# A change to a kernel

A Trainium2 kernel in raw Bass for eight cores. Each change is traced through the code before it is run; then its result is given, and at the end why.

## The inputs

From the reference program:

~~~python
kernel_name = 'mk_rec_standalone_d1_rec_r8_442ca6'
~~~

The reference program's inputs, by name, type and shape, before any split over the cores:

~~~text
r_input_ids: int32 [2048, 64]
L0_rec_item_emb: float32 [25001, 64]
L0_rec_pos_emb: float32 [64, 64]
L0_rec_ln1_g: float32 [2, 64]
L0_rec_ln1_b: float32 [2, 64]
L0_rec_Wq: float32 [2, 64, 64]
L0_rec_bq: float32 [2, 64]
L0_rec_Wk: float32 [2, 64, 64]
L0_rec_bk: float32 [2, 64]
L0_rec_Wv: float32 [2, 64, 64]
L0_rec_bv: float32 [2, 64]
L0_rec_ln2_g: float32 [2, 64]
L0_rec_ln2_b: float32 [2, 64]
L0_rec_W1: float32 [2, 64, 64]
L0_rec_b1: float32 [2, 64]
L0_rec_W2: float32 [2, 64, 64]
L0_rec_b2: float32 [2, 64]
L0_rec_lnf_g: float32 [64]
L0_rec_lnf_b: float32 [64]
L0_rec_out_item_emb: float32 [25000, 64]
~~~

## The kernel

This version passes the check below. Parts that the changes do not touch are left out, as marked.

~~~python
from contextlib import ExitStack
import concourse.bass as bass
from concourse import mybir
F32 = mybir.dt.float32
BF16 = mybir.dt.bfloat16
I32 = mybir.dt.int32
ALU = mybir.AluOpType
ACT = mybir.ActivationFunctionType
AX = mybir.AxisListType.X
P = 128
CORES = 8
LANES = 4
WIDE = 2
TILES = 8
PAIRS = TILES // 2
EPS = 1e-3
SEED = float(0x5F3759DF + 0xCB0000)
MASKED = -(2.0 ** 100)
class Steps:
    def __init__(self, sem, names):
        self.sem = sem
        self.per_pass = len(names)
        self.index = {name: i + 1 for i, name in enumerate(names)}
        assert len(self.index) == len(names)
    def at(self, n, *name):
        return n * self.per_pass + self.index[name]
    def start(self, n):
        return n * self.per_pass
def each(*names):
    return [(name, v) for name in names for v in range(WIDE)]
CHAIN = ("sum", "diff", "m2", "spread", "var64", "seed", "half", "times", "newton", "e1", "e2", "poly", "rstd")
def norm_steps(k):
    return [(name + k,) for name in CHAIN]
def recommender(nc, ids, item_emb, pos_emb, wqT, wkT, wv, w1, w2, cols, rows, out_emb, const, out):
    B, S = ids.shape
    NI, D = item_emb.shape
    NO = out_emb.shape[0]
    MASK_ID = NI - 1
    assert S == 64 and D == 64 and B % P == 0
    BATCH = 16 * LANES
    PASSES = B // BATCH
    T = B * S // P
    GROUPS = B // P
    TQ = T // P if T >= P else 1
    TR = min(T, P)
    HALF = NO // 2
    NSL = 500
    SLICES = NO // NSL
    STORES = GROUPS * SLICES // 2
    SBUFS = 7
    PG = P // BATCH
    SEQS = LANES * PASSES
    PER = 1
    LAG = 4
    RAWS = 4
    EL = 4
    PIECE = 4 * EL
    CHUNK = P * PIECE
    RAW_LOADS = -(-NO // CHUNK)
    ROUNDS = [(k, e) for k in range(RAW_LOADS) for e in range(2) if e == 0 or (k + 1) * CHUNK <= NO]
    assert HALF % NSL == 0 and (NO % CHUNK) % (2 * EL) == 0 and (NO % CHUNK) // (2 * EL) <= P
    ctx = ExitStack()
    with ctx:
        def sem(name):
            return ctx.enter_context(nc.semaphore(name))
        hid = ctx.enter_context(nc.sbuf_tensor("s_hid", [P, B], F32))
        embT = ctx.enter_context(nc.sbuf_tensor("s_embT", [P, HALF], F32))
        outs_all = ctx.enter_context(nc.sbuf_tensor("s_outs", [P, SBUFS * 2 * NSL], F32))
# ... lines 69 to 71 left out
        def sb(name, shape, dt=F32):
            return ph1.enter_context(nc.sbuf_tensor("s_" + name, shape, dt))
        ident = sb("ident", [P, P])
# ... lines 75 to 82 left out
        bd = {k: sb("bd_" + k, [P, P]) for k in ("m", "w1", "w2", "w1b", "w2b")}
        bdv = sb("bdv", [P, P])
        bdg = sb("bdg", [P, 2])
# ... lines 86 to 88 left out
        LT = sb("LT", [P, LANES, 32])
# ... lines 90 to 94 left out
        bv3 = sb("bv3", [P, PAIRS * P], BF16)
# ... lines 96 to 98 left out
        last_i = sb("last_i", [P, PASSES], I32)
        last_all = sb("last_all", [P, PASSES])
        LN = range(LANES)
        GR = range(LANES // WIDE)
        work = sb("work", [P, 14, 512])
        def slot(i):
            return work[:, i, :]
        def tiles(i):
            return work[:, i, :].rearrange("p (t f) -> p t f", f=D)
        tokens = sb("tokens", [P, SEQS, TILES, D])
        def SEQ(n, u):
            return tokens[:, n * LANES + u]
        G = [slot(v) for v in range(WIDE)]
        XN = [tiles(i) for i in (2, 3, 10, 11)]
        KT = [slot(i) for i in (4, 5, 8, 9)]
        QT = [slot(i) for i in (6, 7, 12, 13)]
        BLK = [sb(f"BLK{v}", [P, TILES, P]) for v in range(WIDE)]
        VG = sb("VG", [P, LANES, PAIRS, P])
        RES = [VG[:, u].rearrange("p x f -> p (x f)") for u in LN]
        S2 = sb("S2", [P, 2 * LANES, 512])
        S2T = [S2[:, u, :] for u in LN]
        S2Nb = sb("S2Nb", [P, WIDE, 512])
        def S2N(u, n):
            spare = u < WIDE and n % 2
            return (S2Nb[:, u, :] if spare else S2[:, LANES + u, :]).rearrange("p (t f) -> p t f", f=D)
# ... lines 124 to 132 left out
        GP = PG * D
# ... lines 134 to 141 left out
        st = {k: sb("st_" + k, [P, LANES, TILES]) for k in
              ("max", "den", "rden", "rq", "qs", "qsr", "qtok", "qrow")}
        kflag = [sb(f"kflag{g}", [P, LANES, 32]) for g in GR]
        kflagT = [sb(f"kflagT{g}", [P, P], BF16) for g in GR]
        XLM = sb("XLM", [P, D])
# ... lines 147 to 155 left out
        G2B = sb("G2B", [P, LANES, 32])
# ... lines 157 to 160 left out
        P2T = sb("P2T", [P, PAIRS, P])
        A2 = sb("A2", [P, D])
        X2a = rhat
        X2 = ph1.enter_context(nc.sbuf_tensor("s_X2", [P, PASSES, D], F32))
        pl = [ph1.enter_context(nc.psum_tensor(f"pl{u}", [P, 512], F32)) for u in LN]
        pr = ph1.enter_context(nc.psum_tensor("pr", [P, 512], F32))
        pm = ph1.enter_context(nc.psum_tensor("pm", [P, 512], F32))
        po = [ph1.enter_context(nc.psum_tensor(f"po{i}", [P, 512], F32)) for i in range(2)]
        AT_Q, AT_XL, AT_T, AT_G = P, P + WIDE * TILES, 2 * P, 3 * P
# ... lines 170 to 193 left out
        dve_g = [sem(f"dve_g{g}") for g in GR]
        act_g = [sem(f"act_g{g}") for g in GR]
        pe_g = [sem(f"pe_g{g}") for g in GR]
        dve_row = sem("dve_row")
        act_row = sem("act_row")
        pe_row = sem("pe_row")
        dve_steps = (each("cen1", "hat1") + [("qs",), ("qsr",), ("qtok",)] + [("qrow", k) for k in range(4)]
                     + [(name, v) for v in range(WIDE) for name in ("max", "shift")]
                     + [(name, v) for v in range(WIDE) for name in ("den", "rden", "rq", "prob")]
                     + each("res1", "bn2") + each("cen2", "hat2", "seq2") + [("last", 0), ("last", 1)])
        act_steps = (each("keyT", "qT") + [("kflagT",)] + each("g")
                     + each("v", "exp") + [(h, v) for v in range(WIDE) for h in ("pA", "pB")] + each("yT", "hT", "s2N"))
        pe_steps = each("keyT", "hatT") + [("kflagT",)] + each("g", "v") + [("qs",)] + each("s", "pT", "pv", "xtok", "yT", "h", "o", "s2N")
        DZ = [Steps(dve_z[g], norm_steps("") + [("kflag",)]) for g in GR]
        DY = [Steps(dve_y[g], norm_steps("")) for g in GR]
        DL = [Steps(dve_g[g], dve_steps) for g in GR]
        AL = [Steps(act_g[g], act_steps) for g in GR]
        PL = [Steps(pe_g[g], pe_steps) for g in GR]
        DR = Steps(dve_row, [("now",), ("kept",), ("xlm",), ("abn",)] + norm_steps("_a")
# ... lines 213 to 215 left out
        AR = Steps(act_row, [("qT",), ("exp",), ("a2T",)])
        PR = Steps(pe_row, [("xl",), ("qT",), ("g2",), ("s2",), ("flag",), ("p2T",), ("a2",), ("a2T",), ("o2",)])
# ... lines 218 to 222 left out
        DE = Steps(dve_end, end_steps)
        AE = Steps(act_end, [("yT",), ("hT",), ("fin",)])
        PE = Steps(pe_end, [("yT",), ("h",), ("o",), ("z",), ("fin",)])
# ... lines 226 to 229 left out
        LAST = PASSES - 1
        EARLY = 2 * 19
# ... lines 232 to 235 left out
            home.append((b, used[b]))
        ids_tiles = ids.rearrange("b s -> (b s)").rearrange("(q r p) -> r q p", r=TR, p=P)
        ids_rows = ids.rearrange("b s -> (b s)").rearrange("(c x a p) -> c a x p", x=PAIRS, a=2, p=P)
        ids_last = ids.rearrange("(n u t s) j -> u s t n j", u=LANES, t=TILES, s=2)
        def bc(ap, w=D):
            return ap.unsqueeze(2).broadcast_to([ap.shape[0], ap.shape[1], w])
        zeros = [bd["m"], bd["w1"], bd["w2"], bdv, bdg, bd["w1b"], bd["w2b"], last_i, G2B, bv3, BLK[0], BLK[1], P2T,
                 kflag[0], kflag[1], LT, X2]
        CLEARED = len(zeros) + 1
        CLEARED_ALL = CLEARED + 2 * LANES
        LOADS = 20 + 2 * LANES
        CW = [("ident", ident), ("maskid", maskid), ("later", later), ("ksel", ksel), ("rsel", rsel), ("other", other),
              ("abrow", abrow), ("ab01", ab01)]
        SET_ACT = 5
        SET_IDX, SET_KEPT = 8, 9
        SET_DVE = SET_KEPT + 2 + 3 + 7 + 3 + 2
        FILL_FIRST = 4
        def setup_sp(sp):
            sp.dma_start(ids_in[0:TR], ids_tiles[:, 0], allow_slow_non_contiguous=True).then_inc(ids_loaded, 16)
            sp.dma_start(fill_row[:], item_emb[NI - 1:NI].broadcast_to([P, D])).then_inc(fill_in, 16)
            sp.dma_start(pos[0:S, :], pos_emb).then_inc(pos_in[0], 16)
# ... lines 257 to 267 left out
            for dst, src in plain[:2]:
                sp.dma_start(dst, src, allow_slow_non_contiguous=True).then_inc(loaded, 16)
            for dst, src in plain[2:]:
                sp.dma_start(dst, src, allow_slow_non_contiguous=True).then_inc(loaded, 16)
            sp.wait_ge(cleared, CLEARED)
            for dst, src in into:
# ... lines 274 to 279 left out
        def emb_parts(load):
            left_over = NO - load * CHUNK
            return (P, PIECE) if left_over >= CHUNK else (left_over // (2 * EL), 2 * EL)
        def load_raw(act, load):
            n, items = emb_parts(load)
            if load >= RAWS:
                act.wait_ge(turned, ROUNDS.index((load - RAWS, 1)) + 1)
            act.dma_start(raw[load % RAWS][0:n, 0:items, :].rearrange("p a f -> p (a f)"),
                          out_emb[load * CHUNK:load * CHUNK + n * items].rearrange("(p a) f -> p (a f)", a=items)).then_inc(raw_in[load % RAWS], 16)
        def table_pe(pe, rounds):
            for r in rounds:
                load, e = ROUNDS[r]
                n, items = emb_parts(load)
                pe.wait_ge(raw_in[load % RAWS], 16 * (load // RAWS + 1))
                if r >= len(po):
                    pe.wait_ge(emb_put, r - len(po) + 1)
                for a in range(EL):
                    at = 2 * EL * e + 2 * a
                    m = nc.tensor.transpose(po[r % 2][:, a * P:a * P + n],
                                            raw[load % RAWS][0:n, at:at + 2, :].rearrange("p a f -> p (a f)"), ident[0:n, 0:n])
                m.then_inc(turned, 1)
        def table_act(act, rounds):
            for r in rounds:
                load, e = ROUNDS[r]
                n, items = emb_parts(load)
                at = load * CHUNK // 2
                act.wait_ge(turned, r + 1)
                nc.scalar.activation(embT[:, at:at + n * items // 2].rearrange("q (p a) -> q p a", a=items // 2)[:, :, EL * e:EL * e + EL],
                                     po[r % 2][:, :].rearrange("q (a p) -> q p a", a=EL)[:, 0:n, :], ACT.Copy).then_inc(emb_put, 1)
                if e == 1 and load + RAWS < RAW_LOADS:
                    load_raw(act, load + RAWS)
        def setup_act(act):
            act.dma_start(ident[:], const[:, 0:P]).then_inc(ident_in, 16)
            act.dma_start(cstage[:, 0:const.shape[1]], const[:, :]).then_inc(const_in, 16)
            act.wait_ge(set_pe, 2 + 4)
            nc.scalar.activation(bd["m"][0:D, 0:D], pr[0:D, 0:D], ACT.Copy, scale=0.125).then_inc(set_act, 1)
            nc.scalar.activation(bd["m"][D:P, D:P], pr[D:P, 0:D], ACT.Copy, scale=0.125).then_inc(set_act, 1)
            nc.scalar.activation(m2dup[:, 0:D], pr[0:D, 64:128], ACT.Copy, scale=0.125).then_inc(set_act, 1)
            nc.scalar.activation(m2dup[:, D:P], pr[0:D, 64:128], ACT.Copy, scale=0.125).then_inc(set_act, 1)
            nc.scalar.activation(cbias[:, :], pr[:, 128:130], ACT.Copy, scale=0.125).then_inc(set_act, 1)
        def setup_pool(pool):
            for t in zeros:
                nc.gpsimd.memset(t[:], 0).then_inc(cleared, 1)
            nc.gpsimd.memset(ones_b[:], 1.0).then_inc(cleared, 1)
            pool.wait_ge(cleared, CLEARED)
            for ab in range(2):
                for u in LN:
                    nc.gpsimd.memset(G2B[ab * D:ab * D + D, u, 16 + ab:17 + ab], 1.0).then_inc(cleared, 1)
            pool.wait_ge(cleared, CLEARED_ALL)
            pool.wait_ge(set_dve, SET_KEPT)
            for h in range(2):
                pool.wait_ge(pos_in[h], 16)
        def setup_pe(pe):
            pe.wait_ge(set_dve, 7)
            pe.wait_ge(ident_in, 16)
            nc.tensor.transpose(pl[0][:, 0:TR], idf[0:TR], ident[0:TR, 0:TR]).then_inc(set_pe, 1)
            nc.tensor.transpose(pl[1][:, 0:TR], idn[0:TR], ident[0:TR, 0:TR]).then_inc(set_pe, 1)
            pe.wait_ge(loaded, 16 * LOADS)
            nc.tensor.matmul(pr[:, 0:D], wq_d[:, 0, :], wk_s[:, 0, 0:D], start=True, stop=True).then_inc(set_pe, 1)
            nc.tensor.matmul(pr[0:D, D:P], wq_d[:, 1, 0:D], wk_s[:, 1, 0:D], start=True, stop=True).then_inc(set_pe, 1)
            for l in range(2):
                nc.tensor.matmul(pr[:, P + l:P + l + 1], wk_s[:, l, :], col[0:D, 5 + l:6 + l], start=True, stop=True).then_inc(set_pe, 1)
# ... lines 342 to 345 left out
            def done(ins):
                ins.then_inc(set_dve, 1)
                k[0] += 1
                dve.wait_ge(set_dve, k[0])
# ... lines 350 to 358 left out
            def fill(q):
                nc.vector.tensor_copy(tokens[:, q], fill_row[:].unsqueeze(1).broadcast_to([P, TILES, D])).then_inc(filled, 1)
# ... lines 361 to 368 left out
            def constants():
                dve.wait_ge(const_in, 16)
                at = 0
                for name, tile in CW:
                    if name != "ident":
                        nc.vector.tensor_copy(tile[:], cstage[:, at:at + tile.shape[1]]).then_inc(const_set, 1)
                    at += tile.shape[1]
# ... lines 376 to 417 left out
        def all_set(engine):
            engine.wait_ge(loaded, 16 * LOADS)
            engine.wait_ge(cleared, CLEARED_ALL)
            engine.wait_ge(set_act, SET_ACT)
            engine.wait_ge(const_set, len(CW) - 1)
            engine.wait_ge(set_dve, SET_DVE)
            engine.wait_ge(idflag_made, 1)
        def sequence_made(engine, n, u):
            engine.wait_ge(seq_made, (n * LANES + u + 1) * (TILES // PER))
        def flat(tile, lo=0, hi=512):
            return tile.rearrange("p t f -> p (t f)")[:, lo:hi] if len(tile.shape) == 3 else tile[:, lo:hi]
        def turn(bank, tile, pairs=PAIRS):
            for x in range(pairs):
                m = nc.tensor.transpose(bank[:, x * P:(x + 1) * P], flat(tile, x * P, (x + 1) * P), ident[:])
            return m
        def end_pe(pe, c, step):
            if step == "yT":
                pe.wait_ge(dve_end, DE.at(c, "hatb"))
                m = nc.tensor.transpose(pm[:, 0:GP], cenE.rearrange("p t f -> p (t f)"), ident[:])
            elif step == "h":
                pe.wait_ge(act_end, AE.at(c, "yT"))
                m = nc.tensor.matmul(pm[:, 0:GP], bd["w1b"][:], yTE, start=True, stop=True)
            elif step == "o":
                pe.wait_ge(act_end, AE.at(c, "hT"))
                m = nc.tensor.matmul(pm[:, 0:GP], bd["w2b"][:], hTE, start=True, stop=True)
            elif step == "z":
                pe.wait_ge(dve_end, DE.at(c, "z"))
                m = nc.tensor.transpose(pm[:, 0:GP], zE, ident[:])
            else:
                pe.wait_ge(dve_end, DE.at(c, "hatc"))
                for i in range(PG):
                    m = nc.tensor.transpose(pm[:, i * P:(i + 1) * P], hatE[:, i, :], ident[:])
            m.then_inc(pe_end, 1)
        def end_act(act, c, step):
            act.wait_ge(pe_end, PE.at(c, {"hT": "h"}.get(step, step)))
            if step == "yT":
                m = nc.scalar.activation(yTE, pm[:, 0:GP], ACT.Identity, scale=col[:, 9:10], bias=col[:, 10:11])
            elif step == "hT":
                m = nc.scalar.activation(hTE, pm[:, 0:GP], ACT.Relu, bias=col[:, 7:8])
            else:
                m = nc.scalar.activation(finE, pm[:, 0:PG * P], ACT.Identity, scale=col[:, 12:13], bias=col[:, 13:14])
            m.then_inc(act_end, 1)
# ... lines 460 to 477 left out
        def end_dve(dve, c, step):
            if step == "b":
                if c == 0:
                    dve.wait_ge(pe_g[0], PL[0].at(LAST, "s2N", WIDE - 1))
                dve.wait_ge(dve_row, DR.at(PG * c + PG - 1, "x2"))
                end_norm(dve, c, "b", X2[:, PG * c:PG * c + PG, :])
            elif step == "z":
                dve.wait_ge(pe_end, PE.at(c, "o"))
                nc.vector.scalar_tensor_tensor(out=zE, in0=pm[:, 0:GP], scalar=col[:, 11:12], in1=yTE,
                                               op0=ALU.add, op1=ALU.add).then_inc(dve_end, 1)
            elif step == "c":
                dve.wait_ge(pe_end, PE.at(c, "z"))
                nc.vector.tensor_tensor(zmE, pm[:, 0:GP].rearrange("p (t f) -> p t f", f=D),
                                        bc(last_all[:, PG * c:PG * c + PG]), ALU.mult).then_inc(dve_end, 1)
                dve.wait_ge(dve_end, DE.at(c, "zm"))
                end_norm(dve, c, "c", zmE)
            else:
                dve.wait_ge(act_end, AE.at(c, "fin"))
                for i in range(PG):
                    n = c * PG + i
                    m = nc.vector.tensor_copy(hid[:, n * BATCH:(n + 1) * BATCH].rearrange("p (u t s) -> p u s t", u=LANES, s=2),
                                              finE[:, i * P:(i + 1) * P].rearrange("p (u s t) -> p u s t", u=LANES, t=TILES)[:, :, 0:2, :])
                m.then_inc(dve_end, 1)
        def multiply(pe, group):
            for k in group:
                c, j, half = k // SLICES, k % SLICES // 2, k % 2
                b, use = home[k]
                if k % SLICES == 0:
                    pe.wait_ge(dve_end, DE.at(c, "hid"))
                    pe.wait_ge(emb_put, len(ROUNDS))
                if k == 0:
                    pe.wait_ge(act_g[0], AL[0].at(LAST, "s2N", WIDE - 1))
                if k == EARLY:
                    pe.wait_ge(act_g[1], AL[1].at(LAST, "s2N", WIDE - 1))
                if use > 1:
                    pe.wait_ge(left[b], use - 1)
                at = slice(half * D, half * D + D)
                nc.tensor.matmul(banks[b][:, 0:NSL], hid[at, c * P:(c + 1) * P], embT[at, j * NSL:(j + 1) * NSL],
                                 start=True, stop=True).then_inc(product, 1)
        def leave(engine, group):
            for k in group:
                b, use = home[k]
                q = k // 2
                if q >= SBUFS:
                    engine.wait_ge(stored[q % SBUFS], 16 * (q // SBUFS))
                engine.wait_ge(product, k + 1)
                to = outs[q % SBUFS].rearrange("p (n h) -> p n h", h=2)[:, :, k % 2]
                if engine is nc.scalar:
                    m = nc.scalar.activation(to, banks[b][:, 0:NSL], ACT.Copy)
                else:
                    m = nc.vector.tensor_copy(to, banks[b][:, 0:NSL])
                m.then_inc(left[b], 1)
        def half_pe(pe, first=None, second=None, rows=None, done=None, end=None, slices={}, table=((), ())):
            def point(name):
                return slices.get(name, ())
# ... lines 533 to 538 left out
            if second is not None:
                for v, u in lanes2:
                    pe.wait_ge(dve_g[g2], DL[g2].at(n2, "prob", v))
                    turn(pl[u], XN[u]).then_inc(pe_g[g2], 1)
            if first is not None:
                for v, u in lanes:
                    if not (isinstance(n, int) and n == 0):
                        pe.wait_ge(act_g[g], AL[g].start(n))
                    sequence_made(pe, n, u)
                    turn(pl[u], SEQ(n, u)).then_inc(pe_g[g], 1)
            if rows is not None:
                for gg in GR:
                    pe.wait_ge(dve_g[gg], DL[gg].at(rows, "last", 1))
                if first is not None:
                    pe.wait_ge(dve_g[1 - g], DL[1 - g].at(n, "qs"))
                for u in LN:
                    m = nc.tensor.matmul(pm[32 * u:32 * u + 32, AT_XL:AT_XL + D], LT[:, u, :], dupI[:], start=True, stop=True)
                m.then_inc(pe_row, 1)
            table_pe(pe, table[0])
            if done is not None:
                multiply(pe, point("a2"))
                pe.wait_ge(dve_row, DR.at(done, "p2T", PAIRS - 1))
                for u in LN:
                    for x in range(PAIRS):
                        m = nc.tensor.matmul(pr[32 * u:32 * u + 32, 0:P], P2T[:, x, 32 * u:32 * u + 32],
                                             S2N(u, done)[:, 2 * x:2 * x + 2, :].rearrange("p t f -> p (t f)"),
                                             start=(x == 0), stop=(x == PAIRS - 1), skip_group_check=True)
                m.then_inc(pe_row, 1)
            if end is not None:
                end_pe(pe, end, "yT")
            if second is not None:
                for v, u in lanes2:
                    pe.wait_ge(act_g[g2], AL[g2].at(n2, "pB", v))
                    for t in range(TILES):
                        ab, x = t % 2, t // 2
                        m = nc.tensor.matmul(pl[u][64 * ab:64 * ab + 64, x * P:(x + 1) * P], VG[:, u, x, D * ab:D * ab + D], BLK[v][:, t, :],
                                             start=True, stop=True, skip_group_check=True)
                    m.then_inc(pe_g[g2], 1)
            if first is not None:
                for v, u in lanes:
                    pe.wait_ge(act_g[g], AL[g].at(n, "keyT", v))
                    pe.wait_ge(dve_g[g], DL[g].at(n, "hat1", v))
                    turn(pl[u], XN[u]).then_inc(pe_g[g], 1)
                pe.wait_ge(dve_z[g], DZ[g].at(n, "kflag"))
                if rows is not None:
                    pe.wait_ge(dve_row, DR.at(rows, "xlm"))
                elif g == 1:
                    pe.wait_ge(dve_g[0], DL[0].at(n, "qs"))
                elif n > 0:
                    pe.wait_ge(dve_g[1], DL[1].at(n - 1, "qs"))
                if done is not None:
                    pe.wait_ge(dve_row, DR.at(done, "g2"))
                nc.tensor.transpose(pm[:, 0:P], kflag[g][:].rearrange("p u t -> p (u t)"), ident[:]).then_inc(pe_g[g], 1)
            if done is not None:
                pe.wait_ge(dve_row, DR.at(done, "a2"))
                nc.tensor.transpose(pr[0:D, 0:P], A2[:], ident[:]).then_inc(pe_row, 1)
            if end is not None:
                multiply(pe, point("h"))
                end_pe(pe, end, "h")
            if second is not None:
                for v, u in lanes2:
                    pe.wait_ge(dve_g[g2], DL[g2].at(n2, "res1", v))
                    turn(pl[u], RES[u]).then_inc(pe_g[g2], 1)
            if end is not None:
                multiply(pe, point("o"))
                end_pe(pe, end, "o")
                multiply(pe, point("z"))
                end_pe(pe, end, "z")
            if first is not None:
                for v, u in lanes:
                    pe.wait_ge(act_g[g], AL[g].at(n, "qT", v))
                    nc.tensor.matmul(pl[u][:], bd["m"][:], QT[u][:], start=True, stop=True).then_inc(pe_g[g], 1)
            if done is not None:
                pe.wait_ge(act_row, AR.at(done, "a2T"))
                nc.tensor.matmul(pr[:, P:P + D], rT[:], wv2[:], start=True, stop=True).then_inc(pe_row, 1)
                multiply(pe, point("o2"))
            def values(v, u):
                pe.wait_ge(act_g[g], AL[g].at(n, "g", v))
                nc.tensor.matmul(pl[u][:], ones_b[:], bv3[:], start=True, stop=False, skip_group_check=True)
                for x in range(PAIRS):
                    m = nc.tensor.matmul(pl[u][:, x * P:(x + 1) * P], KT[u][:, x * P:(x + 1) * P], bdv[:],
                                         start=False, stop=(x == PAIRS - 1), skip_group_check=True)
                m.then_inc(pe_g[g], 1)
            def query_sums():
                pe.wait_ge(act_g[g], AL[g].at(n, "kflagT"))
                for v, u in lanes:
                    for x in range(PAIRS):
                        at = AT_Q + v * TILES + 2 * x
                        m = nc.tensor.matmul(pm[:, at:at + 2], KT[u][:, x * P:(x + 1) * P], bdg[:],
                                             start=True, stop=True, skip_group_check=True)
                m.then_inc(pe_g[g], 1)
            def scores(v, u):
                pe.wait_ge(act_g[g], AL[g].at(n, "v", v))
                nc.tensor.matmul(pl[u][:], maskid[:], later[:], start=True, stop=False, skip_group_check=True)
                for x in range(PAIRS):
                    nc.tensor.matmul(pl[u][:, x * P:(x + 1) * P], ksel[32 * v:32 * v + TILES, x * P:(x + 1) * P],
                                     kflagT[g][32 * v:32 * v + TILES, :], start=False, stop=False, skip_group_check=True)
                for k in range(TILES):
                    for ab in range(2):
                        h = slice(64 * ab, 64 * ab + 64)
                        m = nc.tensor.matmul(pl[u][h, k * S:(k + 1) * S], G[v][h, k * S:(k + 1) * S], KT[u][h, k * S:(k + 1) * S],
                                             start=False, stop=(k == TILES - 1), skip_group_check=True)
                m.then_inc(pe_g[g], 1)
# ... lines 642 to 672 left out
            if second is not None:
                for v, u in lanes2:
                    pe.wait_ge(act_g[g2], AL[g2].at(n2, "yT", v))
                    nc.tensor.matmul(pl[u][:], bd["w1"][:], QT[u][:], start=True, stop=True).then_inc(pe_g[g2], 1)
            if end is not None:
                multiply(pe, point("fin"))
                end_pe(pe, end, "fin")
            if second is not None:
                for v, u in lanes2:
                    pe.wait_ge(act_g[g2], AL[g2].at(n2, "hT", v))
                    nc.tensor.matmul(pl[u][:], bd["w2"][:], KT[u][:], start=True, stop=True).then_inc(pe_g[g2], 1)
            if second is not None:
                for v, u in lanes2:
                    pe.wait_ge(dve_g[g2], DL[g2].at(n2, "seq2", v))
                    for x in range(PAIRS):
                        m = nc.tensor.transpose(pl[u][:, x * P:(x + 1) * P], S2T[u][:, x * P:(x + 1) * P], ident[:])
                    m.then_inc(pe_g[g2], 1)
            if rows is not None:
                multiply(pe, point("p2T"))
                pe.wait_ge(act_row, AR.at(rows, "exp"))
                for x in range(PAIRS):
                    m = nc.tensor.transpose(pr[:, x * P:(x + 1) * P], P2[:, x * P:(x + 1) * P], ident[:])
                m.then_inc(pe_row, 1)
            multiply(pe, point("rest"))
        def half_act(act, first=None, second=None, rows=None, done=None, end=None, slices={}, table=((), ())):
            def point(name):
                return slices.get(name, ())
            if second is not None:
                g2, n2 = second
                lanes2 = [(v, g2 * WIDE + v) for v in range(WIDE)]
                for v, u in lanes2:
                    act.wait_ge(pe_g[g2], PL[g2].at(n2, "pT", v))
                    for s in range(2):
                        h = slice(64 * s, 64 * s + 64)
                        nc.scalar.activation(BLK[v][h, :, h], pl[u][h, :].rearrange("p (k i) -> p k i", i=S),
                                             ACT.Copy).then_inc(act_g[g2], 1)
            if first is not None:
                g, n = first
                lanes = [(v, g * WIDE + v) for v in range(WIDE)]
                for v, u in lanes:
                    act.wait_ge(pe_g[g], PL[g].at(n, "keyT", v))
                    nc.scalar.activation(KT[u][:], pl[u][:], ACT.Copy).then_inc(act_g[g], 1)
            table_act(act, table[0])
            if end is not None:
# ... lines 717 to 720 left out
            if first is not None:
                for v, u in lanes:
                    act.wait_ge(pe_g[g], PL[g].at(n, "hatT", v))
                    nc.scalar.activation(QT[u][:], pl[u][:], ACT.Identity, scale=col[:, 0:1], bias=col[:, 1:2]).then_inc(act_g[g], 1)
                act.wait_ge(pe_g[g], PL[g].at(n, "kflagT"))
                nc.scalar.activation(kflagT[g][:], pm[:, 0:P], ACT.Copy).then_inc(act_g[g], 1)
            if done is not None:
                leave(nc.scalar, point("a2"))
                act.wait_ge(pe_row, PR.at(done, "a2T"))
                nc.scalar.activation(rT[:], pr[0:D, 0:P], ACT.Copy).then_inc(act_row, 1)
                leave(nc.scalar, point("o2"))
            if first is not None:
                for v, u in lanes:
                    act.wait_ge(pe_g[g], PL[g].at(n, "g", v))
                    nc.scalar.activation(G[v][:], pl[u][:], ACT.Identity, bias=cbias[:, 0:1]).then_inc(act_g[g], 1)
            if first is not None:
                for v, u in lanes:
                    act.wait_ge(pe_g[g], PL[g].at(n, "v", v))
                    nc.scalar.activation(VG[:, u].rearrange("p x f -> p (x f)"), pl[u][:], ACT.Copy).then_inc(act_g[g], 1)
            table_act(act, table[1])
            if rows is not None:
                leave(nc.scalar, point("q"))
                act.wait_ge(pe_row, PR.at(rows, "qT"))
                nc.scalar.activation(rT[:], pm[0:D, AT_T:AT_T + P], ACT.Copy).then_inc(act_row, 1)
                leave(nc.scalar, point("s2"))
                leave(nc.scalar, point("flag"))
            if second is not None:
                for v, u in lanes2:
                    act.wait_ge(pe_g[g2], PL[g2].at(n2, "yT", v))
                    nc.scalar.activation(QT[u][:], pl[u][:], ACT.Identity, scale=col[:, 2:3], bias=col[:, 3:4]).then_inc(act_g[g2], 1)
            def weights_exp(v, u):
                act.wait_ge(dve_g[g], DL[g].at(n, "shift", v))
                nc.scalar.activation(XN[u][:], XN[u][:], ACT.Exp).then_inc(act_g[g], 1)
            if first is not None:
                weights_exp(*lanes[0])
# ... lines 756 to 760 left out
            if second is not None:
                for v, u in lanes2:
                    act.wait_ge(pe_g[g2], PL[g2].at(n2, "h", v))
                    nc.scalar.activation(KT[u][:], pl[u][:], ACT.Relu, bias=col[:, 4:5]).then_inc(act_g[g2], 1)
            if first is not None and rows is not None:
                weights_exp(*lanes[1])
# ... lines 767 to 770 left out
            if second is not None:
                for v, u in lanes2:
                    act.wait_ge(pe_g[g2], PL[g2].at(n2, "s2N", v))
                    nc.scalar.activation(flat(S2N(u, n2)), pl[u][:], ACT.Copy).then_inc(act_g[g2], 1)
            leave(nc.scalar, point("rest"))
        def norm_step(dve, name, b, e, sem, at):
# ... lines 777 to 804 left out
                dve.wait_ge(sem, at("e1"))
                m = nc.vector.tensor_tensor(b["tmp"], b["tmp"], b["rho"], ALU.mult)
            elif name == "poly":
                dve.wait_ge(sem, at("e2"))
# ... lines 809 to 813 left out
        def half_dve(dve, first=None, second=None, rows=None, done=None, end=None, slices={}, table=((), ())):
# ... lines 815 to 822 left out
            def row_chain(i):
                if rows is not None and i < len(CHAIN):
                    norm_step(dve, CHAIN[i], {q: rs[q][:] for q in rs}, lambda k: rbn[:, k:k + 1], dve_row,
                              lambda step: DR.at(rows, step + "_a"))
            def token_stats(v, u):
                sequence_made(dve, n, u)
                for t in range(TILES):
                    m = nc.vector.bn_stats(bn[:, u, 1, t, :], SEQ(n, u)[:, t, :])
                m.then_inc(dve_b[g], 1)
            def first_norm():
                token_stats(*lanes[0])
                token_stats(*lanes[1])
                dve.wait_ge(dve_b[g], n * WIDE + WIDE)
                for name in CHAIN:
                    norm_step(dve, name, {q: sz[q][:, mine, 1, :] for q in sz}, lambda i: bn[:, mine, 1, :, i],
                              dve_z[g], lambda step: DZ[g].at(n, step))
                for v, u in lanes:
                    nc.vector.scalar_tensor_tensor(out=XN[u][:], in0=bc(sz["sum"][:, u, 1, :]), scalar=-0.5, in1=SEQ(n, u),
                                                   op0=ALU.mult, op1=ALU.add).then_inc(dve_g[g], 1)
                nc.vector.tensor_scalar(kflag[g][:, 0:WIDE, 0:TILES], sz["sum"][:, mine, 1, :], 0.0, None, ALU.is_equal).then_inc(dve_z[g], 1)
                for v, u in lanes:
                    dve.wait_ge(dve_z[g], DZ[g].at(n, "rstd"))
                    dve.wait_ge(dve_g[g], DL[g].at(n, "cen1", v))
                    nc.vector.tensor_tensor(XN[u][:], XN[u][:], bc(sz["rstd"][:, u, 1, :]), ALU.mult).then_inc(dve_g[g], 1)
            def attention_stats(v, u, chain):
                dve.wait_ge(pe_g[g2], PL[g2].at(n2, "xtok", v))
                for t in range(TILES):
                    m = nc.vector.bn_stats(bn[:, u, 0, t, :], pl[u][:, t * D:(t + 1) * D])
                    if t == TILES - 1:
                        m.then_inc(dve_g[g2], 1)
                    if t % 2:
                        row_chain(chain + t // 2)
            def residual(v, u):
                dve.wait_ge(pe_g[g2], PL[g2].at(n2, "pv", v))
                nc.vector.tensor_tensor(flat(RES[u]), pl[u][:], QT[u][:], ALU.add).then_inc(dve_g[g2], 1)
            def center(v, u):
                nc.vector.scalar_tensor_tensor(out=XN[u][:], in0=bc(sz["sum"][:, u, 0, :]), scalar=-0.5,
                                               in1=pl[u][:].rearrange("p (t f) -> p t f", f=D),
                                               op0=ALU.mult, op1=ALU.add).then_inc(dve_g[g2], 1)
            def scale(v, u):
                dve.wait_ge(dve_g[g2], DL[g2].at(n2, "cen2", v))
                nc.vector.tensor_tensor(XN[u][:], XN[u][:], bc(sz["rstd"][:, u, 0, :]), ALU.mult).then_inc(dve_g[g2], 1)
            def shifted_scores(v, u):
                dve.wait_ge(pe_g[g], PL[g].at(n, "s", v))
                nc.vector.tensor_reduce(st["max"][:, u, :], pl[u][:].rearrange("p (k j) -> p k j", j=S), AX, ALU.max).then_inc(dve_g[g], 1)
                dve.wait_ge(dve_g[g], DL[g].at(n, "max", v))
                nc.vector.scalar_tensor_tensor(out=XN[u][:], in0=pl[u][:].rearrange("p (k j) -> p k j", j=S), scalar=MASKED,
                                               in1=bc(st["max"][:, u, :]), op0=ALU.max, op1=ALU.subtract).then_inc(dve_g[g], 1)
            def query_mask(step):
                if step == "half":
                    dve.wait_ge(pe_g[g], PL[g].at(n, "qs"))
                    nc.vector.scalar_tensor_tensor(out=st["qs"][:, mine, :], in0=sz["sum"][:, mine, 1, :], scalar=gsum[:, 0:1],
                                                   in1=pm[:, AT_Q:AT_Q + WIDE * TILES].rearrange("p (u t) -> p u t", t=TILES),
                                                   op0=ALU.mult, op1=ALU.add).then_inc(dve_g[g], 1)
                elif step == "times":
                    dve.wait_ge(dve_g[g], DL[g].at(n, "qs"))
                    nc.vector.tensor_tensor(st["qsr"][:, mine, :], st["qs"][:, mine, :], sz["rstd"][:, mine, 1, :], ALU.mult).then_inc(dve_g[g], 1)
                elif step == "newton":
                    dve.wait_ge(dve_g[g], DL[g].at(n, "qsr"))
                    nc.vector.tensor_scalar(st["qtok"][:, mine, :], st["qsr"][:, mine, :], gsum[:, 1:2], 0.0, ALU.add, ALU.not_equal).then_inc(dve_g[g], 1)
                elif step in ("e1", "e2"):
                    s = 0 if step == "e1" else 1
                    dve.wait_ge(dve_g[g], DL[g].at(n, "qtok"))
                    for ab in range(2):
                        nc.vector.tensor_copy(st["qrow"][64 * ab:64 * ab + 64, mine, s::2],
                                              st["qtok"][64 * s:64 * s + 64, mine, ab::2]).then_inc(dve_g[g], 1)
            def softmax_weights(v, u):
                dve.wait_ge(act_g[g], AL[g].at(n, "exp", v))
                nc.vector.tensor_reduce(st["den"][:, u, :], XN[u][:], AX, ALU.add).then_inc(dve_g[g], 1)
                dve.wait_ge(dve_g[g], DL[g].at(n, "den", v))
                nc.vector.reciprocal(st["rden"][:, u, :], st["den"][:, u, :]).then_inc(dve_g[g], 1)
                dve.wait_ge(dve_g[g], DL[g].at(n, "rden", v))
                nc.vector.tensor_tensor(st["rq"][:, u, :], st["rden"][:, u, :], st["qrow"][:, u, :], ALU.mult).then_inc(dve_g[g], 1)
                dve.wait_ge(dve_g[g], DL[g].at(n, "rq", v))
                nc.vector.tensor_tensor(XN[u][:], XN[u][:], bc(st["rq"][:, u, :]), ALU.mult).then_inc(dve_g[g], 1)
            def next_layer(v, u):
                dve.wait_ge(pe_g[g2], PL[g2].at(n2, "o", v))
                nc.vector.scalar_tensor_tensor(out=S2T[u], in0=pl[u][:], scalar=col[:, 8:9], in1=QT[u],
                                               op0=ALU.add, op1=ALU.add).then_inc(dve_g[g2], 1)
            def last_tokens():
                dve.wait_ge(dve_g[g2], DL[g2].at(n2, "seq2", WIDE - 1))
                if n2 > 0:
                    dve.wait_ge(pe_row, PR.at(n2 - 1, "xl"))
                for ab in range(2):
                    h = slice(64 * ab, 64 * ab + 64)
                    nc.vector.tensor_copy(LT[h, mine2, 0:16].rearrange("p u (s x a) -> p u s x a", s=2, a=2)[:, :, :, :, ab],
                                          S2[h, mine2, :].rearrange("p u (x s k) -> p u s x k", s=2, k=S)[:, :, :, :, S - 1]).then_inc(dve_g[g2], 1)
# ... lines 910 to 913 left out
            if done is not None:
# ... lines 915 to 918 left out
                nc.vector.scalar_tensor_tensor(out=A2[:], in0=pr[:, D:P], scalar=rs["rb"][:, 0:1], in1=A2[:],
                                               op0=ALU.mult, op1=ALU.add).then_inc(dve_row, 1)
            if rows is not None:
                nc.vector.tensor_copy(last_now[:], last_all[:, bass.ds(rows, 1)]).then_inc(dve_row, 1)
# ... lines 923 to 927 left out
                nc.vector.bn_stats(rbn[:], XLM[:]).then_inc(dve_row, 1)
                dve.wait_ge(dve_row, DR.at(rows, "abn"))
                row_chain(0)
                row_chain(1)
                row_chain(2)
            if second is not None:
                residual(*lanes2[0])
                row_chain(3)
                residual(*lanes2[1])
                row_chain(4)
                if end is not None:
                    end_dve(dve, end, "z")
                attention_stats(*lanes2[0], chain=5)
                attention_stats(*lanes2[1], chain=9)
            elif end is not None:
# ... lines 943 to 946 left out
            if done is not None:
                dve.wait_ge(pe_row, PR.at(done, "o2"))
                nc.vector.tensor_tensor(X2a[:], pr[:, P:P + D], row[:, 2, :], ALU.add).then_inc(dve_row, 1)
                dve.wait_ge(dve_row, DR.at(done, "x2a"))
                nc.vector.scalar_tensor_tensor(out=X2[:, bass.ds(done, 1), :].rearrange("p n f -> p (n f)"), in0=X2a[:],
                                               scalar=rs["qm"][:, 0:1], in1=Q2[:], op0=ALU.mult, op1=ALU.add).then_inc(dve_row, 1)
            if rows is not None:
                nc.vector.tensor_scalar(rs["mean"][:], rs["sum"][:], 0.5, None, ALU.mult).then_inc(dve_row, 1)
            if second is not None:
                dve.wait_ge(dve_g[g2], DL[g2].at(n2, "bn2", WIDE - 1))
            for name in CHAIN:
                if second is not None:
# ... lines 959 to 1027 left out
        def cut(*counts, at):
            slices = {}
            for name, count in counts:
                slices[name] = range(at, at + count)
                at += count
            return slices
        SHARE = 5
        def share(i):
            mine = range(min(i * SHARE, len(ROUNDS)), min(i * SHARE + SHARE, len(ROUNDS)))
            return mine[0:2], mine[2:]
        TAIL = range(SLICES, GROUPS * SLICES)
        EVEN, ODD = TAIL[0::2], TAIL[1::2]
# ... lines 1040 to 1054 left out
        with nc.Block() as block:
            @block.sync
            def _(sp):
                setup_sp(sp)
                for q in range(STORES):
                    for item in (2 * q, 2 * q + 1):
                        sp.wait_ge(left[home[item][0]], home[item][1])
                    c, at = 2 * q // SLICES, 2 * q % SLICES * NSL
                    sp.dma_start(out[c * P:(c + 1) * P, at:at + 2 * NSL], outs[q % SBUFS]).then_inc(stored[q % SBUFS], 16)
                for b in range(SBUFS):
                    sp.wait_ge(stored[b], 16 * len(range(b, STORES, SBUFS)))
            @block.gpsimd
            def _(pool):
# ... lines 1068 to 1071 left out
                def gather(i):
                    q, t = i // TILES, i % TILES
                    if t == 0:
                        pool.wait_ge(filled, q + 1)
                    nc.gpsimd.indirect_dma_start(
                        out=tokens[:, q, t, :], out_offset=None, in_=item_emb,
                        in_offset=bass.IndirectOffsetOnAxis(ap=idx_all[:, i:i + 1], axis=0),
                        bounds_check=last_item, oob_is_err=False).then_inc(gathered[q % 2][t // PER], 16)
                def place(j):
                    q, t = j * PER // TILES, j * PER % TILES
                    here = tokens[:, q, t:t + PER, :]
                    pool.wait_ge(gathered[q % 2][t // PER], (q // 2 + 1) * (16 * PER))
                    nc.gpsimd.tensor_tensor(here, here, pos[:].unsqueeze(1).broadcast_to([P, PER, D]), ALU.add).then_inc(pos_added, 1)
                    pool.wait_ge(pos_added, j + 1)
                    nc.gpsimd.tensor_tensor(here, here, bc(kept_all[:, j * PER:(j + 1) * PER]), ALU.mult).then_inc(seq_made, 1)
                GATHERS = SEQS * TILES
# ... lines 1088 to 1093 left out
            def _(act):
                setup_act(act)
                all_set(act)
                for load in range(RAWS):
                    load_raw(act, load)
                all_halves(half_act, act)
                leave(nc.scalar, EVEN)
            @block.tensor
            def _(pe):
                setup_pe(pe)
                all_set(pe)
                all_halves(half_pe, pe)
                multiply(pe, TAIL)
            @block.vector
            def _(dve):
                setup_dve(dve)
                all_set(dve)
                all_halves(half_dve, dve)
                leave(nc.vector, ODD)
# ... lines 1113 to 1116 left out
    ident = np.eye(P)
# ... lines 1118 to 1131 left out
def kernel(**inputs):
# ... lines 1133 to 1150 left out
    aps = [nc.dram_tensor(f"in_{k}", (v[0] if k == "ids" else v).shape, mybir.dt.from_np(v.dtype), kind="ExternalInput").ap() for k, v in arrays.items()]
    users = x["r_input_ids"].shape[0] // CORES
    shape = (users, x["out_item_emb"].shape[0])
    out = nc.dram_tensor("out_scores", shape, F32, kind="ExternalOutput").ap()
# ... lines 1155 to 1158 left out
~~~

## The check

Each version is built for the chip and then run in the instruction-level simulator with its race detector on. The run must end, and the outputs must be finite and agree with the reference within bounds. A version can fail by a data race, a semaphore race, a deadlock, NaN or inf, wrong values, a read of memory that it has not written, or a refusal by the build. The simulator fills memory that was never written with NaN and refuses most reads of bytes that still belong to an earlier tile.

## Change 1, to the kernel above

~~~diff
--- before.py
+++ after.py
@@ -112,9 +112,8 @@
         XN = [tiles(i) for i in (2, 3, 10, 11)]
         KT = [slot(i) for i in (4, 5, 8, 9)]
         QT = [slot(i) for i in (6, 7, 12, 13)]
-        BLK = [sb(f"BLK{v}", [P, TILES, P]) for v in range(WIDE)]
+        PT = [sb(f"PT{v}", [P, 512]) for v in range(WIDE)]
         VG = sb("VG", [P, LANES, PAIRS, P])
-        RES = [VG[:, u].rearrange("p x f -> p (x f)") for u in LN]
         S2 = sb("S2", [P, 2 * LANES, 512])
         S2T = [S2[:, u, :] for u in LN]
         S2Nb = sb("S2Nb", [P, WIDE, 512])
@@ -197,13 +196,13 @@
         dve_row = sem("dve_row")
         act_row = sem("act_row")
         pe_row = sem("pe_row")
-        dve_steps = (each("cen1", "hat1") + [("qs",), ("qsr",), ("qtok",)] + [("qrow", k) for k in range(4)]
+        dve_steps = (each("cen1", "hat1") + [("qs",), ("qsr",), ("qtok",)]
                      + [(name, v) for v in range(WIDE) for name in ("max", "shift")]
                      + [(name, v) for v in range(WIDE) for name in ("den", "rden", "rq", "prob")]
-                     + each("res1", "bn2") + each("cen2", "hat2", "seq2") + [("last", 0), ("last", 1)])
+                     + each("bn2") + each("cen2", "hat2", "seq2") + [("last", 0), ("last", 1)])
         act_steps = (each("keyT", "qT") + [("kflagT",)] + each("g")
-                     + each("v", "exp") + [(h, v) for v in range(WIDE) for h in ("pA", "pB")] + each("yT", "hT", "s2N"))
-        pe_steps = each("keyT", "hatT") + [("kflagT",)] + each("g", "v") + [("qs",)] + each("s", "pT", "pv", "xtok", "yT", "h", "o", "s2N")
+                     + each("v") + [("qrow", k) for k in range(4)] + each("exp") + each("pT", "yT", "hT", "s2N"))
+        pe_steps = each("keyT", "hatT") + [("kflagT",)] + each("g", "v") + [("qs",)] + each("s", "pT", "xtok", "yT", "h", "o", "s2N")
         DZ = [Steps(dve_z[g], norm_steps("") + [("kflag",)]) for g in GR]
         DY = [Steps(dve_y[g], norm_steps("")) for g in GR]
         DL = [Steps(dve_g[g], dve_steps) for g in GR]
@@ -239,7 +238,7 @@
         ids_last = ids.rearrange("(n u t s) j -> u s t n j", u=LANES, t=TILES, s=2)
         def bc(ap, w=D):
             return ap.unsqueeze(2).broadcast_to([ap.shape[0], ap.shape[1], w])
-        zeros = [bd["m"], bd["w1"], bd["w2"], bdv, bdg, bd["w1b"], bd["w2b"], last_i, G2B, bv3, BLK[0], BLK[1], P2T,
+        zeros = [bd["m"], bd["w1"], bd["w2"], bdv, bdg, bd["w1b"], bd["w2b"], last_i, G2B, bv3, P2T,
                  kflag[0], kflag[1], LT, X2]
         CLEARED = len(zeros) + 1
         CLEARED_ALL = CLEARED + 2 * LANES
@@ -568,11 +567,16 @@
                 end_pe(pe, end, "yT")
             if second is not None:
                 for v, u in lanes2:
-                    pe.wait_ge(act_g[g2], AL[g2].at(n2, "pB", v))
+                    pe.wait_ge(act_g[g2], AL[g2].at(n2, "pT", v))
+                    for x in range(PAIRS):
+                        nc.tensor.matmul(pl[u][:, x * P:(x + 1) * P], QT[u][:, x * P:(x + 1) * P], ident[:],
+                                         start=True, stop=False, skip_group_check=True)
                     for t in range(TILES):
-                        ab, x = t % 2, t // 2
-                        m = nc.tensor.matmul(pl[u][64 * ab:64 * ab + 64, x * P:(x + 1) * P], VG[:, u, x, D * ab:D * ab + D], BLK[v][:, t, :],
-                                             start=True, stop=True, skip_group_check=True)
+                        for s in range(2):
+                            h = slice(64 * s, 64 * s + 64)
+                            m = nc.tensor.matmul(pl[u][h, t * D:(t + 1) * D], PT[v][h, t * S:(t + 1) * S],
+                                                 VG[h, u].rearrange("p x f -> p (x f)")[:, t * D:(t + 1) * D],
+                                                 start=False, stop=(t == TILES - 1), skip_group_check=True)
                     m.then_inc(pe_g[g2], 1)
             if first is not None:
                 for v, u in lanes:
@@ -595,15 +599,6 @@
             if end is not None:
                 multiply(pe, point("h"))
                 end_pe(pe, end, "h")
-            if second is not None:
-                for v, u in lanes2:
-                    pe.wait_ge(dve_g[g2], DL[g2].at(n2, "res1", v))
-                    turn(pl[u], RES[u]).then_inc(pe_g[g2], 1)
-            if end is not None:
-                multiply(pe, point("o"))
-                end_pe(pe, end, "o")
-                multiply(pe, point("z"))
-                end_pe(pe, end, "z")
             if first is not None:
                 for v, u in lanes:
                     pe.wait_ge(act_g[g], AL[g].at(n, "qT", v))
@@ -702,10 +697,7 @@
                 lanes2 = [(v, g2 * WIDE + v) for v in range(WIDE)]
                 for v, u in lanes2:
                     act.wait_ge(pe_g[g2], PL[g2].at(n2, "pT", v))
-                    for s in range(2):
-                        h = slice(64 * s, 64 * s + 64)
-                        nc.scalar.activation(BLK[v][h, :, h], pl[u][h, :].rearrange("p (k i) -> p k i", i=S),
-                                             ACT.Copy).then_inc(act_g[g2], 1)
+                    nc.scalar.activation(PT[v][:], pl[u][:], ACT.Copy).then_inc(act_g[g2], 1)
             if first is not None:
                 g, n = first
                 lanes = [(v, g * WIDE + v) for v in range(WIDE)]
@@ -744,6 +736,13 @@
                 nc.scalar.activation(rT[:], pm[0:D, AT_T:AT_T + P], ACT.Copy).then_inc(act_row, 1)
                 leave(nc.scalar, point("s2"))
                 leave(nc.scalar, point("flag"))
+            if first is not None:
+                act.wait_ge(dve_g[g], DL[g].at(n, "qtok"))
+                mine = slice(g * WIDE, (g + 1) * WIDE)
+                for s in range(2):
+                    for ab in range(2):
+                        nc.scalar.activation(st["qrow"][64 * ab:64 * ab + 64, mine, s::2], st["qtok"][64 * s:64 * s + 64, mine, ab::2],
+                                             ACT.Copy).then_inc(act_g[g], 1)
             if second is not None:
                 for v, u in lanes2:
                     act.wait_ge(pe_g[g2], PL[g2].at(n2, "yT", v))
@@ -852,9 +851,6 @@
                         m.then_inc(dve_g[g2], 1)
                     if t % 2:
                         row_chain(chain + t // 2)
-            def residual(v, u):
-                dve.wait_ge(pe_g[g2], PL[g2].at(n2, "pv", v))
-                nc.vector.tensor_tensor(flat(RES[u]), pl[u][:], QT[u][:], ALU.add).then_inc(dve_g[g2], 1)
             def center(v, u):
                 nc.vector.scalar_tensor_tensor(out=XN[u][:], in0=bc(sz["sum"][:, u, 0, :]), scalar=-0.5,
                                                in1=pl[u][:].rearrange("p (t f) -> p t f", f=D),
@@ -880,18 +876,13 @@
                 elif step == "newton":
                     dve.wait_ge(dve_g[g], DL[g].at(n, "qsr"))
                     nc.vector.tensor_scalar(st["qtok"][:, mine, :], st["qsr"][:, mine, :], gsum[:, 1:2], 0.0, ALU.add, ALU.not_equal).then_inc(dve_g[g], 1)
-                elif step in ("e1", "e2"):
-                    s = 0 if step == "e1" else 1
-                    dve.wait_ge(dve_g[g], DL[g].at(n, "qtok"))
-                    for ab in range(2):
-                        nc.vector.tensor_copy(st["qrow"][64 * ab:64 * ab + 64, mine, s::2],
-                                              st["qtok"][64 * s:64 * s + 64, mine, ab::2]).then_inc(dve_g[g], 1)
             def softmax_weights(v, u):
                 dve.wait_ge(act_g[g], AL[g].at(n, "exp", v))
                 nc.vector.tensor_reduce(st["den"][:, u, :], XN[u][:], AX, ALU.add).then_inc(dve_g[g], 1)
                 dve.wait_ge(dve_g[g], DL[g].at(n, "den", v))
                 nc.vector.reciprocal(st["rden"][:, u, :], st["den"][:, u, :]).then_inc(dve_g[g], 1)
                 dve.wait_ge(dve_g[g], DL[g].at(n, "rden", v))
+                dve.wait_ge(act_g[g], AL[g].at(n, "qrow", 3))
                 nc.vector.tensor_tensor(st["rq"][:, u, :], st["rden"][:, u, :], st["qrow"][:, u, :], ALU.mult).then_inc(dve_g[g], 1)
                 dve.wait_ge(dve_g[g], DL[g].at(n, "rq", v))
                 nc.vector.tensor_tensor(XN[u][:], XN[u][:], bc(st["rq"][:, u, :]), ALU.mult).then_inc(dve_g[g], 1)
@@ -931,9 +922,7 @@
                 row_chain(1)
                 row_chain(2)
             if second is not None:
-                residual(*lanes2[0])
                 row_chain(3)
-                residual(*lanes2[1])
                 row_chain(4)
                 if end is not None:
                     end_dve(dve, end, "z")
~~~

### Trace

1. The hunks, in order.
- Allocations: `BLK[v]` ([P,8,128] F32, 4096 B per partition) becomes `PT[v]` ([P,512], 2048 B). `RES`, the alias of `VG`, goes.
- Steps: `dve_steps` loses 4 `qrow` and 2 `res1`. `act_steps` loses `pA`/`pB`, gains `pT` and 4 `qrow`. `pe_steps` loses `pv`.
- `zeros`: `BLK[0]`, `BLK[1]` go.
- `half_pe`, xtok: 4 matmuls of `QT` against `ident` and 16 matmuls of `PT` by `VG`, into bank `pl[u]`.
- `half_pe`: nine lines go, namely the turn of `RES` and the block `multiply o`, `end_pe o`, `multiply z`, `end_pe z`.
- `half_act`: one copy into `PT[v]`; later four copies `qtok` to `qrow`.
- `half_dve`: `residual` and the `e1`/`e2` branch go; `softmax_weights` waits for `qrow`.

2. Space and clearing. SBUF shrinks by 2 x 2048 B. `CLEARED = len(zeros) + 1` follows the shorter list, so `cleared` still matches. Is `PT` read unwritten? ACT writes all 128 partitions and all 512 columns from `pl[u]`, and PE waits `AL[g2].at(n2, "pT", v)` first. No zero padding is needed, because each product uses only one 64-row half.

3. Step counts. Per pass and group, ACT increments keyT 2, qT 2, kflagT 1, g 2, v 2, qrow 4, exp 2, pT 2, yT 2, hT 2, s2N 2. The new qrow code stands after the `v` loop and before `weights_exp`, so the order of the names agrees. PE loses two increments (`pv`) with the two turns: the new matmul group takes the name `xtok`, between `pT` and `yT`. DVE loses 4 + 2 increments with their names. Uses of old names inside the omitted ranges cannot be checked here.

4. Layout of the new product. `scores` leaves tile t=2x+ab, sequence s at partition half ab and column block k=2x+s. `turn` then gives `pl[64s+j, x*128+ab*64+i]`, that is, column t*64+i. So `PT[v][h, t*S:(t+1)*S]` is [64 keys, 64 queries] and `VG[h, u]` at t*64 is [64 keys, 64 features]. The output lands at partitions 64s, columns t*64, as `attention_stats` reads it. `QT` against `ident` transposes each pair to token-major. Shapes and partition starts 0/64 are legal, and the two halves write different quadrants.

5. Do the start flags preserve the residual? x=0 writes columns 0..127 with `start=True`; x=1 writes 128..255 with `start=True`; x=3 does 384..511. The Trainium skill's PSUM page states that such a matmul clears the written-bits of the whole 2 KiB bank over its quadrants, leaving the data. After x=3 only the bits of columns 384..511 are set. Then t=0 (columns 0..63), `start=False`, meets clear bits and overwrites; so do t=1..5. t=6 and t=7 add. The residual is lost for six tiles of eight in every lane, both halves. That yields finite wrong values, provided the run ends.

6. Hazards around xtok. `PT[v]` is shared by both groups: could ACT overwrite it while the other group's xtok still reads? ACT waits for this group's `pT` turn, issued on PE in a later half than that xtok, and matmuls start and complete in program order. `QT[u]` is next rewritten by ACT after PE's `yT`, which follows xtok. `VG[:, u]` is rewritten after the next pass's PE `v`. `pl[u]` is overwritten by PE only after ACT's `pT` copy. These are ordered.

7. `qrow` on ACT. It waits `DL[g].at(n, "qtok")`, and that write is DVE's last on these bytes. The reader waits `AL[g].at(n, "qrow", 3)`. Can the next pass's copies overtake DVE's `rq` read? The next `qtok` count includes this pass's `rq`, so no. In the other direction, the next pass's DVE write of `qtok` comes behind DVE waits for `exp`, an ACT step after `qrow`. Does this new ACT wait close a cycle? `qtok` depends on PE `qs`, behind ACT `kflagT` and earlier steps; the printed part shows no dependence on the ACT work behind the wait. The exact site of `query_sums` is omitted.

8. The removed `end` block. `PE = Steps(pe_end, [yT, h, o, z, fin])` is unchanged, with 5 steps per chunk. `end_pe` is the printed place that increments `pe_end`, and after the change the printed `half_pe` calls it for `yT`, `h` and `fin` only. The `o` and `z` calls were not re-added anywhere in the diff.
Could an omitted part of `half_pe` issue them? The earlier text issued them unconditionally for each `end`. A second copy would give seven increments per chunk against five names. The hunk offsets (595 to 599, then 702 to 697) also leave no line added in between.

9. Count for c=0. PE issues `yT` (`pe_end`=1), then `h` (2). ACT does `hT` after `PE.at(0,"h")`=2. DVE reaches `end_dve(dve, end, "z")`, whose first line is `dve.wait_ge(pe_end, PE.at(c, "o"))`, threshold 3. PE's next increment of `pe_end` is `fin`, and it first waits `dve_end` for `DE.at(0, "hatc")`. On DVE, `hatc` belongs to step "c", which needs `PE.at(c,"z")`=4 and follows "z" in the chain of data. So DVE holds at 2 < 3 for ever, PE's `fin` waits for DVE, and ACT's `fin` waits for PE.

10. Is `end` ever given? `all_halves` is omitted, but `multiply` at k=0 waits `DE.at(0, "hid")`, which only an end chain can reach, and `TAIL` products need c=1 onward. Without the chain no score can be stored either. Besides that, any product indices placed under `point("o")` or `point("z")` are no longer issued on PE, while `leave` and the `sp` stores still wait for them.

11. Weighing. The written-bit fault of step 5 is certain, but it shows only when outputs are compared. The missing `o` and `z` steps stop the run at the first end chunk on every schedule, so outputs never complete. No race was found in the new accesses before that point. The forecast is a hang with DVE waiting for `pe_end` 3 while PE waits for `dve_end` `hatc`.

Verdict before the run: it deadlocks (chance of passing: 2 in 100).

### Result

The version deadlocked.

~~~text
DeadlockException: Deadlock detected!
simulate(): machine quiescent with 64 timeline(s) still parked — deadlock:
  core 0 I-103: parked on SemWait { wait: SyncWait { sync_type: semaphore, id: 159, ant_name: Some("left0"), wait_mode: sem_ge_imm, wait_value: Some(1), wait_reg: None }, receive_overhead_ns: 0 }
  core 0 I-1392: parked on SemWait { wait: SyncWait { sync_type: semaphore, id: 151, ant_name: Some("pe_g1"), wait_mode: sem_ge_imm, wait_value: Some(89), wait_reg: None }, receive_overhead_ns: 8 }
[cut]
~~~

## Trying a fix

Steps 8 and 9 found this deadlock. The message's `pe_g1` value 89 is 3 * 24 + 17, `yT` of lane 0 in pass 3; `left0` value 1 awaits a first product. The list is cut. The repair restores `o` and `z`, and also mends step 5's hidden fault.

~~~diff
--- before.py
+++ after.py
@@ -572,10 +572,10 @@
                         nc.tensor.matmul(pl[u][:, x * P:(x + 1) * P], QT[u][:, x * P:(x + 1) * P], ident[:],
                                          start=True, stop=False, skip_group_check=True)
-                    for t in range(TILES):
-                        for s in range(2):
-                            h = slice(64 * s, 64 * s + 64)
-                            m = nc.tensor.matmul(pl[u][h, t * D:(t + 1) * D], PT[v][h, t * S:(t + 1) * S],
-                                                 VG[h, u].rearrange("p x f -> p (x f)")[:, t * D:(t + 1) * D],
-                                                 start=False, stop=(t == TILES - 1), skip_group_check=True)
+                        for t in (2 * x, 2 * x + 1):
+                            for s in range(2):
+                                h = slice(64 * s, 64 * s + 64)
+                                m = nc.tensor.matmul(pl[u][h, t * D:(t + 1) * D], PT[v][h, t * S:(t + 1) * S],
+                                                     VG[h, u].rearrange("p x f -> p (x f)")[:, t * D:(t + 1) * D],
+                                                     start=False, stop=(t % 2 == 1), skip_group_check=True)
                     m.then_inc(pe_g[g2], 1)
             if first is not None:
@@ -600,4 +600,8 @@
                 multiply(pe, point("h"))
                 end_pe(pe, end, "h")
+                multiply(pe, point("o"))
+                end_pe(pe, end, "o")
+                multiply(pe, point("z"))
+                end_pe(pe, end, "z")
             if first is not None:
                 for v, u in lanes:
~~~

Each end chunk again makes five increments of `pe_end`, in the order of its names, so DVE passes `z` and later reaches `hatc`. Each pair's residual now has its two tiles added before the next `start=True` clears the bank's written-bits, so all eight tiles keep it. Space and step counts stay as they are. What remains is a conflict in left-out lines, such as an alias among the end buffers; the printed order shows none. Chance of passing: 86 in 100.

The patched version passed the check.

The run confirms that the program ends with values within bounds; the patched version was not run on a chip. The patch cures the fault, adds no wait beyond the restored calls, and gives up no part of the change. The regrouped products ran only together with the restored calls. The regrouping adds and removes no wait and no increment, so the end of the hang is due to the restored calls; what the regrouping does to the values was not run alone. "`yT` of lane 0" names the wrong lane: v=0 of group 1 is lane u=2.

## Why change 1 failed

The rule comes from the code: a `wait_ge` needs its increments. Before the change, the deleted block issued `o` and `z` between `h` and `fin`, so DVE's waits were met, and `residual` added `QT` on DVE, where written-bits play no part. The printed messages name no wait on `pe_end`, but they fit it: in `half_dve` the `z` wait stands before `attention_stats`, and PE's `yT` of the same half likely needs what DVE makes after that. In PSUM, where a group adds to columns already written, its additions must be issued before another `start=True` in the same bank and quadrants. A chip would be harmed, because the same wait can never be met there (not run).

The trace in hindsight. The forecast of a hang was right, and steps 8 and 9 decided it. Step 11 misplaces one engine: "PE waits for `dve_end` `hatc`". The `yT` increment of `pe_g1` was not issued, and `half_pe` prints the `h` matmul, which needs ACT's `yT`, before `fin`; PE therefore likely stopped earlier, in the left-out part. Step 9's dependence of `fin` is sound, but ACT likely stopped at the `yT` wait. Step 5's fault was never run without the hang. The result settles step 8's doubt about unseen calls. Steps 6 and 10 leaned on left-out `all_halves`, step 6 without saying so; steps 3 and 7 named left-out sites that they could not check.

To carry over. When a block is deleted from one engine's program, recount every semaphore that the block incremented against the step list and the other engines' waits, including increments unrelated to the edit's purpose.
